# Weight-block preparation in the prologue of a fused conditioned-norm GLU kernel with fast 2x2 products and ternary down projection

A Trainium2 kernel in Tile, reviewed for correctness before it was run.

## The reference

~~~python
import numpy as np
import jax
import jax.numpy as jnp
def _softmax(x, axis=-1):
    return jax.nn.softmax(x, axis=axis)
def _gelu(x):
    return jax.nn.gelu(x, approximate=True)
def _silu(x):
    return jax.nn.silu(x)
def _sigmoid(x):
    return jax.nn.sigmoid(x)
def _layernorm(x, axis=-1, eps=1e-05):
    m = jnp.mean(x, axis=axis, keepdims=True)
    v = jnp.var(x, axis=axis, keepdims=True)
    return (x - m) / jnp.sqrt(v + eps)
def _scatter_add(tgt, idx, src, axis=0):
    return tgt.at[idx].add(src)
def _segment_sum(src, seg, n):
    return jax.ops.segment_sum(src, seg, n)
kernel_name = 'mk_cond_seq_d1_seqx_r2_8b4419'
def setup_inputs(seed: int=0):
    np.random.seed(seed)
    _w = jnp.asarray
    def _rec_inputs():
        import jax
        import jax.numpy as jnp
        _rk = jax.random.key(seed)
        x = -0.0003929 + 0.9999 * jax.random.normal(jax.random.fold_in(_rk, 1), (4, 1024, 512), jnp.float32)
        _lenS = 1024 - jax.random.randint(jax.random.fold_in(_rk, 7), (4,), 0, max(1, 1024 // 4) + 1, jnp.int32)
        _lenS2 = 1024 - jax.random.randint(jax.random.fold_in(_rk, 8), (4,), 0, max(1, 1024 // 4) + 1, jnp.int32)
        cond_256 = -0.0209273 + 1.04763 * jax.random.normal(jax.random.fold_in(_rk, 11), (4, 128), jnp.float32)
        return (x, cond_256)
    x, cond_256 = _rec_inputs()
    def _L0_cond_setup():
        import jax, jax.numpy as jnp
        import numpy as np
        EPS = 1e-06
        def act_quant(x):
            scale = 127.0 / jnp.clip(jnp.max(jnp.abs(x), axis=-1, keepdims=True), 1e-05, None)
            return jnp.clip(jnp.round(x * scale), -128.0, 127.0) / scale
        def weight_quant(w):
            scale = 1.0 / jnp.clip(jnp.mean(jnp.abs(w)), 1e-05, None)
            return jnp.clip(jnp.round(w * scale), -1.0, 1.0) / scale
        key = jax.random.key(seed)
        k0, k1, k2, k3, k4 = jax.random.split(key, 5)
        B, S, D, FF, C = (4, 2048, 512, 2048, 128)
        return {'x': jax.random.normal(k0, (B, S, D), jnp.float32), 'cond': jax.random.normal(k1, (B, C), jnp.float32), 'norm_w': jax.random.normal(k2, (D, C), jnp.float32) * 0.02, 'up_w': jax.random.normal(k3, (2 * FF, D), jnp.float32) * 0.02, 'down_w': jax.random.normal(k4, (D, FF), jnp.float32) * 0.02}
    _L0_cond_all = _L0_cond_setup()
    _L0_cond_in = {k: v for k, v in _L0_cond_all.items() if k in ('norm_w', 'up_w', 'down_w')}
    del _L0_cond_all
    return {'x': x, 'cond_256': cond_256, 'L0_cond_norm_w': _L0_cond_in['norm_w'], 'L0_cond_up_w': _L0_cond_in['up_w'], 'L0_cond_down_w': _L0_cond_in['down_w']}
def reference(x, cond_256, L0_cond_norm_w, L0_cond_up_w, L0_cond_down_w):
    import jax
    import jax.numpy as jnp
    def _L0_cond_ref(x, cond, norm_w, up_w, down_w):
        import jax, jax.numpy as jnp
        import numpy as np
        EPS = 1e-06
        def act_quant(x):
            scale = 127.0 / jnp.clip(jnp.max(jnp.abs(x), axis=-1, keepdims=True), 1e-05, None)
            return jnp.clip(jnp.round(x * scale), -128.0, 127.0) / scale
        def weight_quant(w):
            scale = 1.0 / jnp.clip(jnp.mean(jnp.abs(w)), 1e-05, None)
            return jnp.clip(jnp.round(w * scale), -1.0, 1.0) / scale
        scale = cond @ norm_w.T + 1.0
        ms = jnp.mean(x * x, axis=-1, keepdims=True)
        h = x * (scale[:, None, :] * jax.lax.rsqrt(ms + EPS))
        u = h @ up_w.T
        val, gate = jnp.split(u, 2, axis=-1)
        h = val * jax.nn.gelu(gate, approximate=False)
        hq = h + jax.lax.stop_gradient(act_quant(h) - h)
        wq = down_w + jax.lax.stop_gradient(weight_quant(down_w) - down_w)
        y = hq @ wq.T
        return y + x
    x = _L0_cond_ref(x, cond_256, L0_cond_norm_w, L0_cond_up_w, L0_cond_down_w)
    return x
_drawn_inputs = setup_inputs
def setup_inputs(seed=0):
    import zlib
    import numpy as np
    out = dict(_drawn_inputs(seed))
    spreads = {}
    factors = {}
    for name, (base, spread) in spreads.items():
        noise = np.random.default_rng([zlib.crc32(name.encode()), seed]).standard_normal(out[name].shape)
        drawn = base * np.exp(spread * noise) if base else spread * noise
        out[name] = jnp.asarray(drawn.astype(out[name].dtype))
    for name, factor in factors.items():
        out[name] = (out[name] * factor).astype(out[name].dtype)
    return out
~~~

## The kernel before

This version read memory that it had not written, or went out of bounds:

~~~text
RuntimeError: Attempt to read data for sbuf tensor sg_0_92 (id: 19) accessed memory that's uninitialized
~~~

~~~python
from contextlib import ExitStack
import concourse.bass as bass
import concourse.tile as tile
from concourse import bass_isa, mybir
from concourse.masks import make_identity
from concourse._compat import with_exitstack
F32 = mybir.dt.float32
F16 = mybir.dt.float16
BF16 = mybir.dt.bfloat16
I32 = mybir.dt.int32
AF = mybir.ActivationFunctionType
ALU = mybir.AluOpType
AX = mybir.AxisListType
PSUM = bass.MemoryType.PSUM
P = 128
EXPONENT = 0x7F800000
MAGIC = 1.5 * 2.0**23
EPS = 1e-6
W_UP = 2.0**12
X_UP = 2.0**8
C_ALL = 7
SX = {0: 0, 1: 1, 4: 2, 5: 3, 6: 4}
SY = {3: 0, 2: 1}
@with_exitstack
def glu_quant_kernel(
    ctx: ExitStack,
    tc: tile.TileContext,
    x: bass.AP,
    cond: bass.AP,
    norm_w: bass.AP,
    up_w: bass.AP,
    down_w: bass.AP,
    out: bass.AP,
):
    nc = tc.nc
    PE, ACT, DVE, POOL, SP = nc.tensor, nc.scalar, nc.vector, nc.gpsimd, nc.sync
    B, S, D = x.shape
    C = cond.shape[1]
    FF = down_w.shape[1]
    TOK = 512
    HALF = D // 2
    NA = TOK // P
    NK = D // P
    NJ = FF // P
    xf = x.flatten_outer_dims()
    of = out.flatten_outer_dims()
    xv = xf.rearrange("(b h a r) d -> b a r h d", b=B, h=2, a=NA)
    G = P // B
    cpool = ctx.enter_context(tc.tile_pool(name="const", bufs=1))
    sm = ctx.enter_context(tc.tile_pool(name="small", bufs=2))
    wpool = ctx.enter_context(tc.tile_pool(name="work", bufs=2))
    psum = ctx.enter_context(tc.tile_pool(name="psum", bufs=2, space=PSUM))
    ident = cpool.tile([P, P], F32, name="ident")
    neghalf = cpool.tile([P, 4], F32, name="neghalf")
    DVE.memset(neghalf, -0.5)
    one = cpool.tile([P, 1], F32, name="one")
    DVE.memset(one, 1.0)
    ones = one.to_broadcast([P, P])
    R = cpool.tile([P, 2, NA * 2048], F32, name="R")
    M_AT = NA * C_ALL * HALF
    NSLOT = NJ + 2
    H = cpool.tile([P, NSLOT, 2, TOK], F32, name="H")
    wd = cpool.tile([P, NJ, D], BF16, name="wd")
    SXY = cpool.tile([P, 2, 7, 2, HALF], F16, name="SXY")
    s_dram = tc.dram_tile([NJ, P, 7 * 2 * HALF], F16, name="s_dram")
    eye_dram = tc.dram_tile([P * (P + 1)], F32, name="eye_dram")
    eye = H[:, 8, 0, : P + 1]
    DVE.memset(eye, 0.0)
    DVE.memset(eye[:, 0:1], 1.0)
    warm = H[:, 9, 0].bitcast(F16)[:, :TOK]
    DVE.memset(warm, 0.0)
    ACT.dma_start(out=eye_dram.rearrange("(p c) -> p c", p=P), in_=eye)
    ACT.dma_start(out=ident, in_=eye_dram[: P * P].rearrange("(p c) -> p c", p=P))
    rows_dram = tc.dram_tile([P, D], F32, name="rows_dram")
    def t_view(b):
        v = R[:, b % 2].bitcast(F16)[:, : NA * C_ALL * 2 * HALF]
        return v.rearrange("p (a c l k t) -> p a c l k t", a=NA, c=C_ALL, l=2, k=2)
    def q_view(b):
        v = R[:, b % 2].bitcast(BF16)
        return v.rearrange("p (h j t) -> p h j t", h=2, j=NJ)
    def m_view(b, h):
        return R[:, b % 2, M_AT + TOK * h : M_AT + TOK * (h + 1)]
    XP = R[:, 0, 0:4096].bitcast(F16)
    XP = XP.rearrange("p (l k t) -> p l k t", l=2, k=NK)
    S_more = R[:, 0, 4096 : 4096 + 7 * HALF].bitcast(F16).rearrange(
        "p (c w f) -> p c w f", c=7, w=2
    )
    A21 = R[:, 0, 6144 : 6144 + 768].bitcast(F16).rearrange("p (n w f) -> p n w f", n=3, w=2)
    def s_tile(g):
        if g >= NJ:
            return SXY[:, (g + 1) % 2]
        return S_more if g % 3 == 2 else SXY[:, g % 3]
    def h_slots(g, n=1):
        s = g % NSLOT
        return H[:, s : s + n]
    def pow2_floor(t):
        ti = t.bitcast(I32)
        DVE.tensor_scalar(ti, ti, EXPONENT, None, ALU.bitwise_and)
    def bank(tag, bufs, shape=None, name=None):
        return psum.tile(shape or [P, TOK], F32, name=name or tag, tag=tag, bufs=bufs)
    def po_bank(name, shape=None):
        return bank("po", 3, shape, name)
    condT = cpool.tile([P, B], F32, name="condT")
    scT = cpool.tile([P, NK, B], F32, name="scT")
    dx = cpool.tile([P, B], F32, name="dx")
    ux = cpool.tile([P, B], F32, name="ux")
    nw = R[:, 1, 0:512].rearrange("p (k c) -> p k c", k=NK)
    nwT = R[:, 1, 512:1024]
    cg = R[:, 1, 1024:1152].rearrange("p (b o) -> p b o", b=B)
    junk = R[:, 1, 2048:4096].rearrange("p (n d) -> p n d", d=D)
    cn = sm.tile([B, C], F32, name="cn", bufs=1)
    def cond_load():
        SP.dma_start(out=nw, in_=norm_w.rearrange("(k p) c -> p k c", p=P))
        SP.dma_start(out=cn, in_=cond)
    def cond_prep():
        pc = bank("E", 2, [P, B], "pc")
        PE.transpose(pc, cn, ident[:B, :B])
        DVE.tensor_copy(condT, pc)
        pt = bank("E", 2, [P, D], "pt")
        for k in range(NK):
            PE.transpose(pt[:, k * P : (k + 1) * P], nw[:, k, :], ident)
        ACT.copy(nwT, pt)
    def cond_scale():
        pq = bank("A", 2, [P, NK, B], "pq")
        for k in range(NK):
            PE.matmul(pq[:, k, :], nwT[:, k * P : (k + 1) * P], condT, start=True, stop=True)
        DVE.tensor_scalar(scT, pq, 1.0, None, ALU.add)
    def cond_largest():
        mx = sm.tile([P, B], F32, name="mx", bufs=1)
        DVE.tensor_reduce(
            mx, scT.rearrange("p k b -> p b k"), AX.X, ALU.max, apply_absolute_value=True
        )
        pm = bank("A", 2, [B, P], "pm")
        PE.transpose(pm, mx, ident)
        return pm
    def cond_range(pm):
        d4 = sm.tile([B, 1], F32, name="d4", bufs=1)
        DVE.tensor_reduce(d4, pm, AX.X, ALU.max)
        DVE.tensor_scalar(d4, d4, 1e-30, None, ALU.max)
        pow2_floor(d4)
        dg = sm.tile([B, B], F32, name="dg", bufs=1)
        DVE.tensor_scalar(dg, ident[:B, :B], d4, 1.0 / X_UP, ALU.mult, ALU.mult)
        pd = bank("A", 2, [P, B], "pd")
        PE.matmul(pd, ones[:B, :], dg, start=True, stop=True)
        DVE.tensor_copy(dx, pd)
        DVE.reciprocal(ux, dx)
        DVE.tensor_scalar(scT[:, :, 0], scT[:, :, 0], ux[:, 0:1], None, ALU.mult)
    def cond_rows():
        DVE.tensor_copy(cg, condT.rearrange("p (b o) -> p b o", o=1).to_broadcast([P, B, G]))
        pq = po_bank("pq_rows")
        PE.matmul(pq, cg.rearrange("p b o -> p (b o)"), nwT, start=True, stop=True)
        rows = junk[:, 0]
        DVE.tensor_scalar(rows, pq, 1.0, None, ALU.add)
        SP.dma_start(out=rows_dram, in_=rows)
    def cond_load_scale(b):
        sc = wpool.tile([P, D], F32, name=f"sc_{b}", tag="sc", bufs=1)
        for n in range(P // G):
            SP.dma_start(out=sc[n * G : (n + 1) * G, :], in_=rows_dram[b * G : (b + 1) * G, :])
        return sc
    def cond_bring(b, sc):
        DVE.tensor_scalar(sc, sc, ux[:, b : b + 1], None, ALU.mult)
    sw = cpool.tile([P, NJ, 2], F32, name="sw")
    sg0 = sm.tile([P, NJ, 2], F32, name="sg_0", tag="sg")
    up_v = up_w.rearrange("(t j p) d -> j p t d", t=2, p=P)
    W_SLOT = {1: 12, 2: 13, 0: 14}
    iv = {}
    pw = {}
    def wn(j):
        return H[:, W_SLOT[j % 3]]
    def wf(j):
        return H[:, 15 + j % 2].rearrange("p t (n f) -> p (t n) f", n=2)
    sf = H[:, 17].rearrange("p t (n f) -> p (t n) f", n=2)
    def w_load(j):
        for t in (1, 0):
            SP.dma_start(out=wn(j)[:, t], in_=up_v[j][:, t])
    def w_range(j, t0=0, t1=2):
        t = slice(t0, t1)
        am = sm.tile([P, 2], F32, name=f"wam_{j}_{t0}", tag="wam")[:, t]
        DVE.tensor_reduce(am, wn(j)[:, t], AX.X, ALU.max, apply_absolute_value=True)
        DVE.tensor_scalar(am, am, 1e-30, None, ALU.max)
        pow2_floor(am)
        DVE.tensor_scalar(sw[:, j, t], am, 1.0 / W_UP, None, ALU.mult)
        if j not in iv:
            iv[j] = sm.tile([P, 2], F32, name=f"iv_{j}", tag="iv", bufs=3)
        DVE.reciprocal(iv[j][:, t], sw[:, j, t])
    def w_gain(j):
        DVE.tensor_scalar(sg0[:, j, :], sw[:, j, :], dx[:, 0:1], None, ALU.mult)
    def w_scale(j, ts=(1, 0), eng=POOL):
        for t in ts:
            w = wn(j)[:, t]
            eng.tensor_scalar(w, w, iv[j][:, t : t + 1], 1.0, ALU.mult, ALU.mult)
    def w_turn(j, banks=None, ts=(1, 0)):
        if j not in pw:
            pw[j] = banks or [po_bank(f"pw_{j}_{t}") for t in (1, 0)]
        for t in ts:
            n = 1 - t
            for k in range(NK):
                PE.transpose(
                    pw[j][n][:, k * P : (k + 1) * P], wn(j)[:, t, k * P : (k + 1) * P], ident
                )
    def a_parts(j):
        s = s_tile(j)
        return s[:, 0:2], A21[:, j % 3], s[:, 5]
    def w_high(j, ts=(1, 0)):
        gate, a21, a22 = a_parts(j)
        g, v = (p.rearrange("p (n f) -> p n f", n=2) for p in pw[j])
        if 1 in ts:
            ACT.copy(gate[:, :, 0], g)
        if 0 in ts:
            ACT.copy(a21[:, 0], v[:, 0])
            ACT.copy(a22[:, 0], v[:, 1])
    def w_low(j, ts=(1, 0)):
        gate, a21, a22 = a_parts(j)
        g, v = (p.rearrange("p (n f) -> p n f", n=2) for p in pw[j])
        if 1 in ts:
            DVE.tensor_tensor(gate[:, :, 1], g, gate[:, :, 0], ALU.subtract)
        if 0 in ts:
            DVE.tensor_tensor(a21[:, 1], v[:, 0], a21[:, 0], ALU.subtract)
            DVE.tensor_tensor(a22[:, 1], v[:, 1], a22[:, 0], ALU.subtract)
    def w_evac(j):
        for n in range(2):
            ACT.copy(wf(j)[:, 2 * n : 2 * n + 2].rearrange("p n f -> p (n f)"), pw[j][n])
    def s_sums(j):
        a11, a12, a21, a22 = (wf(j)[:, n] for n in range(4))
        POOL.tensor_tensor(sf[:, 0], a21, a22, ALU.add)
        POOL.tensor_tensor(sf[:, 2], a11, a21, ALU.subtract)
        POOL.tensor_tensor(sf[:, 1], sf[:, 0], a11, ALU.subtract)
        POOL.tensor_tensor(sf[:, 3], a12, sf[:, 1], ALU.subtract)
    def s_parts(j):
        s = s_tile(j)
        return (s[:, 2:5], sf[:, 0:3]), (s[:, 6:7], sf[:, 3:4])
    def s_high(j):
        for s, f in s_parts(j):
            ACT.copy(s[:, :, 0], f)
    def s_low(j, eng):
        for s, f in s_parts(j):
            eng.tensor_tensor(s[:, :, 1], f, s[:, :, 0], ALU.subtract)
    def s_spill(j):
        SP.dma_start(out=s_dram[j], in_=s_tile(j).rearrange("p c w f -> p (c w f)"))
    CUT = 5 * 2 * HALF
    def s_load_x(g):
        s = s_tile(g)[:, 0:5].rearrange("p c w f -> p (c w f)")
        SP.dma_start(out=s, in_=s_dram[g % NJ, :, :CUT])
    def s_load_y(g):
        s = s_tile(g)[:, 5:7].rearrange("p c w f -> p (c w f)")
        SP.dma_start(out=s, in_=s_dram[g % NJ, :, CUT:])
    wmean = cpool.tile([P, 1], F32, name="wmean")
    wsc = cpool.tile([P, 1], F32, name="wsc")
    wsum = cpool.tile([P, 2 * NK], F32, name="wsum")
    HF = FF // 2
    ND = 2 * NK
    def d_part(n):
        return R[:, 1, n * HF : (n + 1) * HF]
    def d_load(n):
        c, u = n // 2, n % 2
        SP.dma_start(out=d_part(n), in_=down_w[c * P : (c + 1) * P, u * HF : (u + 1) * HF])
    def d_sum(n):
        jk = wpool.tile([P, HF], BF16, name=f"djk_{n}", tag="gm", bufs=1)
        ACT.activation(jk, d_part(n), AF.Abs, accum_out=wsum[:, n : n + 1])
    def d_total():
        part = sm.tile([P, 1], F32, name="wpart", bufs=1)
        DVE.tensor_reduce(part, wsum, AX.X, ALU.add)
        pm = po_bank("pmean", [P, 1])
        PE.matmul(pm, ones, part, start=True, stop=True)
        DVE.tensor_scalar(wmean, pm, 1.0 / (D * FF), 1e-5, ALU.mult, ALU.max)
        DVE.reciprocal(wsc, wmean)
    def d_round(n):
        dn = d_part(n)
        DVE.tensor_scalar(dn, dn, wsc, 1.0, ALU.mult, ALU.min)
        DVE.tensor_scalar(dn, dn, -1.0, MAGIC, ALU.max, ALU.add)
    def d_put(n):
        c, u = n // 2, n % 2
        tn = wpool.tile([P, HF], BF16, name=f"tn_{n}", tag="gm", bufs=1)
        ACT.activation(tn, d_part(n), AF.Copy, bias=-MAGIC)
        SP.dma_start_transpose(wd[:, u * NJ // 2 : (u + 1) * NJ // 2, c * P : (c + 1) * P], tn)
    def rsqrt(ssq, rs):
        DVE.tensor_scalar(ssq, ssq, 1.0 / D, EPS, ALU.mult, ALU.add)
        POOL.tensor_tensor(rs, ssq, neghalf[:, : rs.shape[-1]], ALU.pow)
    class Tokens:
        def __init__(self, b, a, at=None, nx_at=None):
            self.b, self.a = b, a
            if at is None:
                self.xn = wpool.tile([P, 2, D], F32, name=f"xn_{b}_{a}", tag="xn", bufs=1)
                self.xt = wpool.tile([P, 4, HALF], F32, name=f"xt_{b}_{a}", tag="xt", bufs=1)
            else:
                v = h_slots(at, 2)
                self.xn = v[:, 0]
                self.xt = v[:, 1].rearrange("p h (n d) -> p (h n) d", n=2)
            self.nx_at = nx_at
        def load(self):
            SP.dma_start(out=self.xn, in_=xv[self.b, self.a])
        def norm(self):
            b, a = self.b, self.a
            jk = self.xt.rearrange("p (h n) d -> p h (n d)", h=2)
            ssq = sm.tile([P, 2], F32, name=f"ssq_{b}_{a}", tag="ssq")
            self.rs = sm.tile([P, 2], F32, name=f"rs_{b}_{a}", tag="rs")
            for h in range(2):
                ACT.activation(
                    jk[:, h], self.xn[:, h], AF.Square, accum_out=ssq[:, h : h + 1]
                )
            rsqrt(ssq, self.rs)
        def scale(self, sc):
            xn, xt = self.xn, self.xt
            for h in range(2):
                if self.b == 1:
                    r = self.rs[:, h : h + 1]
                    DVE.scalar_tensor_tensor(xn[:, h], xn[:, h], r, sc, ALU.mult, ALU.mult)
                    continue
                ACT.activation(xn[:, h], xn[:, h], AF.Copy, scale=self.rs[:, h : h + 1])
                POOL.tensor_tensor(xn[:, h], xn[:, h], sc, ALU.mult)
            if self.b > 1:
                self.sums()
        def sums(self):
            xn, xt = self.xn, self.xt
            b11, b21 = xn[:, 0, :HALF], xn[:, 0, HALF:]
            b12, b22 = xn[:, 1, :HALF], xn[:, 1, HALF:]
            POOL.tensor_tensor(xt[:, 3], b22, b12, ALU.subtract)
            POOL.tensor_tensor(xt[:, 1], b12, b11, ALU.subtract)
            POOL.tensor_tensor(xt[:, 2], xt[:, 3], b11, ALU.add)
            POOL.tensor_tensor(xt[:, 0], b21, xt[:, 2], ALU.subtract)
        def parts(self):
            nx = self.nx
            return [
                (nx[:, 0:2], self.xn[:, 0].rearrange("p (c d) -> p c d", c=2)),
                (nx[:, 2:3], self.xn[:, 1:2, HALF:]),
                (nx[:, 3:7], self.xt),
            ]
        def high(self):
            if self.nx_at is None:
                self.nx = wpool.tile(
                    [P, C_ALL, 2, HALF], F16, name=f"nx_{self.b}_{self.a}", tag="nx", bufs=1
                )
            else:
                v = h_slots(self.nx_at, 2).bitcast(F16).rearrange("p s h t -> p (s h t)")
                self.nx = v[:, : C_ALL * 2 * HALF].rearrange(
                    "p (c l d) -> p c l d", c=C_ALL, l=2
                )
            for n, f in self.parts():
                ACT.copy(n[:, :, 0], f)
        def low(self, eng):
            for n, f in self.parts():
                eng.tensor_tensor(n[:, :, 1], f, n[:, :, 0], ALU.subtract)
        def turn(self):
            SP.dma_start_transpose(
                t_view(self.b)[:, self.a].rearrange("p c l k t -> p (c l k) t"),
                self.nx.rearrange("p c l d -> p (c l d)"),
            )
    TERMS = [(w, 1 - w, k) for w in (1, 0) for k in range(2)] + [(0, 0, k) for k in range(2)]
    def product(c, g, ps, start, stop):
        s = s_tile(g)[:, SX[c] if c in SX else 5 + SY[c]]
        s = s.rearrange("p w (k f) -> p w k f", k=2)
        tv = t_view(g // NJ)
        o = ps.rearrange("p (a t) -> p a t", t=P)
        for n, (w, l, k) in enumerate(TERMS):
            PE.matmul(
                o, s[:, w, k, :], tv[:, :, c, l, k, :],
                start=start and n == 0, stop=stop and n == len(TERMS) - 1,
                skip_group_check=True,
            )
    def plain(j, t, h, ps):
        gate, a21, a22 = a_parts(j)
        a = [gate[:, 0], gate[:, 1]] if t else [a21, a22]
        a = [v.rearrange("p w (k f) -> p w k f", k=2) for v in a]
        terms = [(w, 1 - w, k) for k in range(NK) for w in (1, 0)]
        high = [(0, 0, k) for k in range(NK)]
        terms = high + terms if j < 2 else terms + high
        for n, (w, l, k) in enumerate(terms):
            PE.matmul(
                ps, a[k // 2][:, w, k % 2, :], XP[:, l, k, h * TOK : (h + 1) * TOK],
                start=n == 0, stop=n == len(terms) - 1,
            )
    sg = {0: sg0}
    def gains(b):
        sg[b] = sm.tile([P, NJ, 2], F32, name=f"sg_{b}", tag="sg")
        DVE.tensor_scalar(sg[b], sw, dx[:, b : b + 1], None, ALU.mult)
    def gain(g, t):
        return sg[g // NJ][:, g % NJ, t : t + 1]
    def h_half(g, h):
        return h_slots(g)[:, 0, h]
    def nothing():
        pass
    def plain_half(j, h, between=nothing):
        pg = bank("A", 2, name=f"pg_{j}_{h}") if h else bank("B", 1, name=f"pg_{j}_{h}")
        plain(j, 1, h, pg)
        t1 = wpool.tile([P, TOK], F32, name=f"g_{j}_{h}", tag="t1")
        ACT.activation(t1, pg, AF.Gelu, scale=gain(j, 1))
        between()
        pv = bank("E", 2, name=f"pv_{j}_{h}")
        plain(j, 0, h, pv)
        DVE.scalar_tensor_tensor(h_half(j, h), pv, gain(j, 0), t1, ALU.mult, ALU.mult)
    live = {}
    def slot(g, x=nothing, y=nothing, z=nothing, middle=nothing, late=nothing):
        up = g < B * NJ
        prev = live.pop(g - 1, None)
        if up:
            cur = live[g] = {}
            cur["A"] = bank("A", 2, name=f"A_{g}")
            product(0, g, cur["A"], True, True)
            pb = bank("B", 1, name=f"B_{g}")
            ACT.copy(pb, cur["A"])
            cur["E"] = bank("E", 2, name=f"E_{g}")
            product(4, g, cur["E"], True, True)
            cur["v"] = wpool.tile([P, TOK], F32, name=f"v_{g}", tag="v")
            ACT.copy(cur["v"], cur["E"])
            product(1, g, pb, False, True)
            cur["t1"] = wpool.tile([P, TOK], F32, name=f"t1_{g}", tag="t1")
            ACT.activation(cur["t1"], pb, AF.Gelu, scale=gain(g, 1))
        if prev:
            product(3, g - 1, prev["A"], False, True)
            DVE.scalar_tensor_tensor(
                h_half(g - 1, 0), prev["A"], gain(g - 1, 0), prev["t1"], ALU.mult, ALU.mult
            )
        x()
        if up:
            product(5, g, cur["A"], False, True)
            cur["t2"] = wpool.tile([P, TOK], F32, name=f"t2_{g}", tag="t2")
            ACT.copy(cur["t2"], cur["A"])
        middle()
        y()
        if prev:
            product(2, g - 1, prev["E"], False, True)
            DVE.tensor_tensor(prev["t2"], prev["E"], prev["t2"], ALU.add)
            ACT.activation(prev["t2"], prev["t2"], AF.Gelu, scale=gain(g - 1, 1))
        if up:
            product(6, g, cur["A"], False, True)
            DVE.tensor_tensor(cur["v"], cur["A"], cur["v"], ALU.add)
        if prev:
            DVE.scalar_tensor_tensor(
                h_half(g - 1, 1), prev["v"], gain(g - 1, 0), prev["t2"], ALU.mult, ALU.mult
            )
        late()
        z()
    def pair_max(b, i, h):
        v = h_slots(b * NJ + 2 * i, 2)[:, :, h].rearrange("p j t -> p t j")
        m = m_view(b, h)
        if i == 0:
            return [lambda: DVE.tensor_reduce(m, v, AX.X, ALU.max, apply_absolute_value=True)]
        gm = []
        def largest():
            gm.append(wpool.tile([P, TOK], F32, name=f"gm_{b}_{i}_{h}", tag="gm", bufs=1))
            DVE.tensor_reduce(gm[0], v, AX.X, ALU.max, apply_absolute_value=True)
        return [largest, lambda: DVE.tensor_tensor(m, m, gm[0], ALU.max)]
    ready = sm.tile([P, 1], F32, name="ready", bufs=1)
    DVE.memset(ready, 0.0)
    def get_ready():
        POOL.partition_all_reduce(ready, ready, P, bass_isa.ReduceOp.max)
    def am_tile(b):
        return wpool.tile([P, 2 * TOK], F32, name=f"am_{b}", tag="am", bufs=1)
    def token_max(b, h, am):
        c = slice(h * TOK, (h + 1) * TOK)
        POOL.partition_all_reduce(am[:, c], m_view(b, h), P, bass_isa.ReduceOp.max)
    def token_scale(h, am):
        c = slice(h * TOK, (h + 1) * TOK)
        yield 0.5, lambda: DVE.tensor_scalar(
            am[:, c], am[:, c], 1e-5, 1.0 / 127.0, ALU.max, ALU.mult
        )
        def part(n):
            c = slice(n * P, (n + 1) * P)
            return lambda: DVE.reciprocal(am[:, c], am[:, c])
        for n in range(h * NA, (h + 1) * NA):
            yield 0.9, part(n)
    def token_undo(am, dq, h, pd=None):
        n = slice(h * NA, (h + 1) * NA)
        if pd is None:
            pd = po_bank(f"pdq_{h}", [P, NA])
        for a in range(NA):
            c = (h * NA + a) * P
            PE.matmul(
                pd[:, a : a + 1], am[0:1, c : c + P], one[0:1, :], start=True, stop=True
            )
        DVE.reciprocal(dq[:, n], pd)
        DVE.tensor_scalar(dq[:, n], dq[:, n], wmean, None, ALU.mult)
    def grid_of(b, i, h):
        return h_slots(b * NJ + 2 * i, 2)[:, :, h], q_view(b)[:, h, 2 * i : 2 * i + 2]
    def quant_scale(b, i, h, s):
        v, _ = grid_of(b, i, h)
        r = s[:, h * TOK : (h + 1) * TOK].rearrange("p (o t) -> p o t", o=1)
        DVE.tensor_tensor(v, v, r.to_broadcast([P, 2, TOK]), ALU.mult)
    def quant_round(b, i, h):
        v, q = grid_of(b, i, h)
        DVE.tensor_scalar(q, v, MAGIC, MAGIC, ALU.add, ALU.subtract)
    def quant_up(b, i, h):
        v, _ = grid_of(b, i, h)
        ACT.activation(v, v, AF.Copy, bias=MAGIC)
    def quant_down(b, i, h):
        v, q = grid_of(b, i, h)
        ACT.activation(q, v, AF.Copy, bias=-MAGIC)
    def rows_of(b, h, a):
        r = b * S + h * TOK + a * P
        return slice(r, r + P)
    def down_load(b, h, a):
        xr = wpool.tile([P, D], F32, name=f"xr_{b}_{h}_{a}", tag="xr")
        SP.dma_start(out=xr, in_=xf[rows_of(b, h, a), :])
        return xr
    def down_mm(b, h, a, po, js):
        q = q_view(b)
        for j in js:
            PE.matmul(
                po, q[:, h, j, a * P : (a + 1) * P], wd[:, j, :],
                start=j == 0, stop=j == NJ - 1,
            )
    def down_end(b, h, a, po, xr, dq):
        n = h * NA + a
        DVE.scalar_tensor_tensor(xr, po, dq[:, n : n + 1], xr, ALU.mult, ALU.add)
        SP.dma_start(out=of[rows_of(b, h, a), :], in_=xr)
    ctx.enter_context(tc.manual_schedule())
    start_t = sm.tile([P, 1], F32, name="start_t", bufs=1)
    ACT.activation(start_t, neghalf[:, 0:1], AF.Gelu)
    X0 = H[:, 4:8].rearrange("p s h d -> p (s h) d")
    def first_load(n):
        SP.dma_start(
            out=X0[:, n : n + 2],
            in_=xf[n * P : (n + 2) * P, :].rearrange("(s p) d -> p s d", p=P),
        )
    ssq0 = sm.tile([P, 8], F32, name="ssq0", bufs=1)
    rs0 = sm.tile([P, 8], F32, name="rs0", bufs=1)
    def first_sums(n):
        ACT.activation(junk[:, n % 4], X0[:, n], AF.Square, accum_out=ssq0[:, n : n + 1])
        DVE.scalar_tensor_tensor(
            junk[:, (n + 1) % 4], X0[:, n + 1], 1.0, X0[:, n + 1], ALU.mult, ALU.mult,
            accum_out=ssq0[:, n + 1 : n + 2],
        )
    def rsqrt_newton(t, y):
        z = sm.tile([P, NA], F32, name="newton", bufs=1)
        DVE.tensor_scalar(t, t, 1.0 / D, EPS, ALU.mult, ALU.add)
        DVE.tensor_scalar(
            y.bitcast(I32), t.bitcast(I32), 0x7FFFFFFF, 1, ALU.bitwise_xor, ALU.logical_shift_right
        )
        DVE.tensor_scalar(y, y, 1.31 * 2.0**62, None, ALU.mult)
        for _ in range(3):
            DVE.tensor_tensor(z, y, y, ALU.mult)
            DVE.scalar_tensor_tensor(z, z, -0.5, t, ALU.mult, ALU.mult)
            DVE.scalar_tensor_tensor(y, z, 1.5, y, ALU.add, ALU.mult)
    def first_scale(n, eng):
        r = rs0[:, n : n + 1]
        if eng is ACT:
            ACT.activation(X0[:, n], X0[:, n], AF.Copy, scale=r)
        else:
            eng.tensor_scalar(X0[:, n], X0[:, n], r, 1.0, ALU.mult, ALU.mult)
    def first_turn(n, pts):
        for k in range(NK):
            c = (n % NA) * P
            PE.transpose(pts[k][:, c : c + P], X0[:, n, k * P : (k + 1) * P], ident)
    def first_high(h, k, pt):
        c = slice(h * TOK, (h + 1) * TOK)
        ACT.activation(XP[:, 0, k, c], pt, AF.Copy, scale=scT[:, k, 0:1])
    def first_low(h, k, pt):
        c = slice(h * TOK, (h + 1) * TOK)
        DVE.scalar_tensor_tensor(
            XP[:, 1, k, c], pt, scT[:, k, 0:1], XP[:, 0, k, c], ALU.mult, ALU.subtract
        )
    def keep_warm(n):
        pz = bank("A", 2, name="pz")
        for i in range(n):
            PE.matmul(pz, warm[:, :P], warm, start=True, stop=True)
    first_load(0)
    cond_load()
    first_load(2)
    w_load(0)
    first_load(4)
    w_load(1)
    first_load(6)
    w_load(2)
    keep_warm(10)
    for n in (0, 2):
        first_sums(n)
    cond_prep()
    keep_warm(2)
    rsqrt_newton(ssq0[:, 0:4], rs0[:, 0:4])
    cond_scale()
    keep_warm(2)
    pm = cond_largest()
    ptx = [po_bank(f"ptx_0_{k}") for k in range(3)] + [bank("B", 1, name="ptx_0_3")]
    w_range(0, 1, 2)
    for n in range(NA):
        first_scale(n, ACT)
    cond_range(pm)
    for n in range(NA):
        first_turn(n, ptx)
    w_scale(0, (1,), DVE)
    w_turn(0, [bank("E", 2, name=f"pw_0_{t}") for t in (1, 0)], (1,))
    first_high(0, 0, ptx[0])
    w_high(0, (1,))
    w_low(0, (1,))
    first_low(0, 0, ptx[0])
    w_range(0, 0, 1)
    w_scale(0, (0,))
    w_gain(0)
    for k in range(1, NK):
        first_high(0, k, ptx[k])
        first_low(0, k, ptx[k])
    w_turn(0, ts=(0,))
    w_high(0, (0,))
    w_low(0, (0,))
    w_range(1)
    w_gain(1)
    w_scale(1)
    for n in (4, 6):
        first_sums(n)
    w_evac(0)
    plain_half(0, 0)
    rsqrt(ssq0[:, 4:8], rs0[:, 4:8])
    for n in range(4, 8):
        first_scale(n, ACT if n % 2 else POOL)
    w_turn(1)
    w_high(1)
    w_low(1)
    w_evac(1)
    w_load(3)
    plain_half(1, 0)
    ptx = [po_bank(f"ptx_1_{k}") for k in range(3)] + [bank("B", 1, name="ptx_1_3")]
    for n in range(NA, 2 * NA):
        first_turn(n, ptx)
    for k in range(NK):
        first_high(1, k, ptx[k])
        first_low(1, k, ptx[k])
    w_load(4)
    w_range(2)
    w_gain(2)
    w_scale(2)
    plain_half(0, 1)
    D_LOAD = {0: (4, 5), 1: (6, 7), 2: (0, 1), 3: (2, 3)}
    D_SUM = {1: (4, 5), 2: (6, 7), 3: (0, 1), 4: (2, 3)}
    D_ROUND = {5 + n: n for n in range(ND)}
    PAIRS = {3: [(0, 0), (0, 1)], 4: [(1, 0), (1, 1)], 14: [(6, 0), (6, 1)]}
    for n in range(8):
        PAIRS[6 + n] = [(2 + n // 2, n % 2)]
    TOKENS = {6: 0, 8: 1, 10: 2, 12: 3}
    toks = {}
    def first_batch(j, sc):
        if j + 4 < NJ:
            w_load(j + 4)
        for n in D_LOAD.get(j, ()):
            d_load(n)
        if j in TOKENS:
            t = toks[j] = toks[j + 1] = Tokens(1, TOKENS[j])
            t.load()
        if j - 2 in TOKENS:
            toks[j - 2].turn()
        t = toks.get(j)
        odd = t is not None and j not in TOKENS
        if j + 1 < NJ:
            s_sums(j + 1)
        if odd:
            t.sums()
        if j + 3 < NJ:
            w_range(j + 3)
            w_gain(j + 3)
            w_scale(j + 3)
        plain_half(j, 0)
        for i, h in PAIRS.get(j, ()):
            for f in pair_max(0, i, h):
                f()
        if j + 1 < NJ:
            s_high(j + 1)
            s_low(j + 1, POOL)
            s_spill(j + 1)
        if j + 2 < NJ:
            w_turn(j + 2)
            w_high(j + 2)
            w_low(j + 2)
            w_evac(j + 2)
        plain_half(j, 1)
        if j == 5:
            d_total()
        if t and not odd:
            t.norm()
        if t and not odd:
            t.scale(sc)
        for n in D_SUM.get(j, ()):
            d_sum(n)
        if j - 1 in D_ROUND:
            d_put(D_ROUND[j - 1])
        if odd:
            t.high()
            t.low(DVE)
        if j in D_ROUND:
            d_round(D_ROUND[j])
        if j in (NJ - 3, NJ - 1):
            s_load_x(NJ + (j - NJ + 3) // 2)
            s_load_y(NJ + (j - NJ + 3) // 2)
    for n in D_LOAD[0] + D_LOAD[1]:
        d_load(n)
    s_sums(0)
    s_high(0)
    s_low(0, POOL)
    s_spill(0)
    cond_rows()
    w_turn(2)
    w_high(2)
    w_low(2)
    plain_half(1, 1)
    w_load(5)
    w_range(3)
    w_gain(3)
    w_scale(3)
    s_sums(1)
    s_high(1)
    s_low(1, POOL)
    s_spill(1)
    w_evac(2)
    w_turn(3)
    w_high(3)
    w_low(3)
    w_evac(3)
    for n in D_SUM[1]:
        d_sum(n)
    for j in range(2, NJ):
        if j == 4:
            sc = cond_load_scale(1)
            cond_bring(1, sc)
        first_batch(j, sc if j >= 4 else None)
    PIECES = [
        (0, 0), (0, 1), (1, 0), (1, 1), (2, 0), (3, 0), (4, 0), (5, 0), (6, 0), (2, 1), (7, 0),
        (3, 1), (4, 1), (5, 1), (6, 1), (7, 1),
    ]
    BY_VECTOR = {(0, 0), (0, 1), (1, 0), (4, 0), (6, 0), (7, 0), (7, 1)}
    DOWN = {7: 1, 8: 1, 9: 1, 10: 1, 11: 2, 12: 2}
    SLOT_US = 9.07
    TILE_US = 3.45
    OWN_US = 3.0
    class Filler:
        def __init__(self):
            self.items = []
        def add(self, slot, cost, f, due=None):
            self.items.append((slot, cost, f, due))
        def run(self, now, budget):
            n = 0
            while n < len(self.items):
                slot, cost, f, due = self.items[n]
                assert due is None or now <= due, (now, due)
                if slot > now or (cost > budget and due != now):
                    n += 1
                    if slot <= now:
                        break
                    continue
                del self.items[n]
                budget -= cost
                f(now)
            return budget
    AFTER = {"x": "y", "y": "z"}
    def after(now, n=1):
        j, p = now
        for _ in range(n):
            j, p = (j, AFTER[p]) if p in AFTER else (j + 1, "x")
        return j, p
    def add_pair(dve, act, b, i, h, at, then=None):
        steps = pair_max(b, i, h)
        for n, f in enumerate(steps):
            def go(now, f=f, last=n == len(steps) - 1):
                f()
                if last and then:
                    then(now)
            dve.add(at, 1.25 if n == 0 else 0.72, go)
    def add_pieces(dve, act, b, s, pieces, at):
        for i, h in pieces:
            slot = min(2 * i + 2, 6 if h == 0 else 8)
            def go(now, i=i, h=h, slot=slot):
                quant_scale(b, i, h, s)
                if (i, h) in BY_VECTOR:
                    quant_round(b, i, h)
                else:
                    act.add(after(now), 1.05, lambda now: quant_up(b, i, h), (slot, "y"))
                    act.add(after(now), 1.05, lambda now: quant_down(b, i, h), (slot, "y"))
            cost = 1.29 + (0.8 if (i, h) in BY_VECTOR else 0)
            dve.add(at, cost, go, (slot, "z" if (i, h) in BY_VECTOR else "x"))
    state = {}
    for b in range(1, B):
        dve, act = Filler(), Filler()
        gains(b)
        am = am_tile(b - 1)
        dq = state[b - 1] = sm.tile([P, 2 * NA], F32, name=f"dq_{b}", tag="dq")
        last_pair = NJ // 2 - 1
        for h in range(2):
            add_pair(
                dve, act, b - 1, last_pair, h, (0, "xz"[h]),
                lambda now, h=h: token_max(b - 1, h, am),
            )
        for h in range(2):
            for cost, f in token_scale(h, am):
                dve.add((1, "x"), cost, lambda now, f=f: f())
        add_pieces(dve, act, b - 1, am, PIECES, (2, "x"))
        for i in range(NJ // 2 - 1):
            for h in range(2):
                add_pair(dve, act, b, i, h, (2 * i + 3, "x"))
        steps = {}
        if b + 1 < B:
            sc = cond_load_scale(b + 1)
            bring = lambda b=b, sc=sc: cond_bring(b + 1, sc)
            steps[1, "z"] = [(bring, (0.4, 0))]
            p0 = b * NJ + 12
            plan = [
                (None, p0, ((6, "z"), (7, "x"), (7, "y"), (9, "y"), (10, "x"), (10, "z"))),
                (p0 + 4, None, ((9, "y"), (10, "x"), (10, "y"), (11, "y"), (12, "x"), (12, "x"))),
                (None, None, ((10, "y"), (11, "x"), (11, "y"), (13, "x"), (13, "y"), (13, "z"))),
                (p0 + 2, p0 + 4, ((9, "z"), (12, "x"), (12, "y"), (13, "z"), (14, "x"), (14, "y"))),
            ]
            for a, (at, nx_at, places) in enumerate(plan):
                def make(a=a, at=at, nx_at=nx_at, b=b):
                    toks[a] = Tokens(b + 1, a, at, nx_at)
                    toks[a].load()
                fs = [
                    make,
                    lambda a=a: toks[a].norm(),
                    lambda a=a, sc=sc: toks[a].scale(sc),
                    lambda a=a: toks[a].high(),
                    lambda a=a: toks[a].low(DVE),
                    lambda a=a: toks[a].turn(),
                ]
                costs = ((0, 0), (0, 1.6), (0, 1.5), (0, 2.1), (2.6, 0), (0, 0))
                for place, f, c in zip(places, fs, costs):
                    steps.setdefault(place, []).append((f, c))
        for j in range(NJ):
            g = b * NJ + j
            downs = [(n // NA, n % NA) for n in range(2 * NA)]
            done = sum(v for k, v in DOWN.items() if k < j)
            downs = downs[done : done + DOWN.get(j, 0)] if b + 1 < B else []
            xrs = [down_load(b - 1, h, a) for h, a in downs]
            pos = []
            left = SLOT_US + TILE_US * len(downs) - OWN_US + 0.4
            mine = {p: [sum(c[e] for _, c in steps.get((j, p), ())) for e in range(2)] for p in "xyz"}
            left -= sum(mine[p][0] for p in "xyz")
            act_left = {"x": 2.7, "y": 2.2 if downs else 1.1, "z": 0}
            def run(p):
                nonlocal left
                for f, _ in steps.get((j, p), ()):
                    f()
                if p == "x":
                    cap = min(left, 3.9 - mine["x"][0] - (0 if downs else mine["y"][0]))
                    left -= cap - dve.run((j, p), cap)
                elif p == "z":
                    left = dve.run((j, p), left)
                if p != "z":
                    act.run((j, p), act_left[p] - mine[p][1])
            def middle():
                for h, a in downs:
                    pos.append(po_bank(f"po_{b}_{h}_{a}"))
                    down_mm(b - 1, h, a, pos[-1], range(NJ))
            def late():
                for (h, a), xr, po in zip(downs, xrs, pos):
                    down_end(b - 1, h, a, po, xr, dq)
            if j == 5:
                for h in range(2):
                    token_undo(am, dq, h)
            if j == NJ - 1:
                get_ready()
            elif b == 1 and j == 0:
                get_ready()
            slot(g, lambda: run("x"), lambda: run("y"), lambda: run("z"), middle, late)
            if g + 2 < B * NJ and (g + 2 >= NJ + 2):
                s_load_x(g + 2)
            if g + 1 < B * NJ and (g + 1 >= NJ + 2):
                s_load_y(g + 1)
        assert not act.items and not dve.items, (b, dve.items, act.items)
    b = B - 1
    am = am_tile(b)
    dq = sm.tile([P, 2 * NA], F32, name="dq_end", tag="dq")
    last = NJ // 2 - 1
    old = [(n // NA, n % NA) for n in range(2 * NA)]
    XO = SXY.rearrange("p s c w f -> p (s c w f)").bitcast(F32)
    OLD_AT = {2: 1792, 3: 2304, 4: 2816, 5: 0, 6: 512}
    old_x = {}
    def old_load(n):
        if n in OLD_AT:
            xr = XO[:, OLD_AT[n] : OLD_AT[n] + D]
            SP.dma_start(out=xr, in_=xf[rows_of(b - 1, *old[n]), :])
        else:
            xr = down_load(b - 1, *old[n])
        old_x[n] = xr
    def old_tile(n):
        h, a = old[n]
        name = f"po_{b}_{h}_{a}"
        po = bank({3: "E", 5: "A", 7: "E"}[n], 2, name=name) if n in (3, 5, 7) else po_bank(name)
        down_mm(b - 1, h, a, po, range(NJ))
        return lambda: down_end(b - 1, h, a, po, old_x[n], state[b - 1])
    for n in range(5):
        old_load(n)
    ends = [old_tile(0)]
    def half_max(h):
        for f in pair_max(b, last, h):
            f()
        token_max(b, h, am)
    def first_half():
        half_max(0)
        ends.append(old_tile(1))
    slot(B * NJ, x=first_half, z=lambda: half_max(1))
    def half_steps(h):
        for _, f in token_scale(h, am):
            yield f
        for i in range(NJ // 2):
            yield lambda i=i: quant_scale(b, i, h, am)
            if i % 3 == 2:
                yield lambda i=i: quant_round(b, i, h)
            else:
                def rounds(i=i):
                    quant_up(b, i, h)
                    quant_down(b, i, h)
                yield rounds
    XR = R[:, (b - 1) % 2, 0 : 2 * NA * D].rearrange("p (n d) -> p n d", d=D)
    def last_loads():
        for n in range(2 * NA):
            SP.dma_start(out=XR[:, n], in_=xf[rows_of(b, n // NA, n % NA), :])
    work = list(half_steps(0))
    per = -(-len(work) // (2 * NA - 3))
    for n in range(2, 2 * NA):
        if n == 2:
            for i in (5, 6):
                old_load(i)
        ends.pop(0)()
        ends.append(old_tile(n))
        if n == NA:
            old_load(2 * NA - 1)
            last_loads()
        for f in work[:per]:
            f()
        del work[:per]
    for f in work + ends:
        f()
    pdq = bank("B", 1, [P, 2 * NA], name="pdq_end")
    work = list(half_steps(1))
    for h in range(2):
        token_undo(am, dq, h, pdq[:, h * NA : (h + 1) * NA])
        if h == 0:
            pos = [bank(tag, 2, name=f"po_end_0_{tag}{n}") for tag in "AE" for n in range(2)]
        else:
            pos = [po_bank(f"po_end_1_{a}") for a in range(3)] + [bank("A", 2, name="po_end_1_3")]
        cut = NJ - 4
        for j in range(0, cut, 2):
            for a in range(NA):
                down_mm(b, h, a, pos[a], (j, j + 1))
            for f in work[:4]:
                f()
            del work[:4]
        for f in work:
            f()
        work = []
        for a in range(NA):
            down_mm(b, h, a, pos[a], range(cut, NJ))
            down_end(b, h, a, pos[a], XR[:, h * NA + a], dq)
_INS = ["x", "cond_256", "L0_cond_norm_w", "L0_cond_up_w", "L0_cond_down_w"]
_OUTS = [((4, 1024, 512), "float32")]
def kernel(**inputs):
    import numpy as _np
    import concourse.bacc as _bacc
    import concourse.tile as _tile
    from concourse import mybir as _mybir
    from concourse.bass_utils import run_bass_kernel_spmd as _run
    nc = _bacc.Bacc("TRN2", target_bir_lowering=False, num_devices=1)
    arrays, args = {}, []
    for name in _INS:
        a = _np.ascontiguousarray(inputs[name])
        arrays[f"in_{name}_dram"] = a
        args.append(nc.dram_tensor(f"in_{name}_dram", a.shape, _mybir.dt.from_np(a.dtype), kind="ExternalInput").ap())
    for i, (shape, dtype) in enumerate(_OUTS):
        dt = _mybir.dt.from_np(_np.dtype(dtype))
        args.append(nc.dram_tensor(f"out_{i}_dram", shape, dt, kind="ExternalOutput").ap())
    with _tile.TileContext(nc) as tc:
        glu_quant_kernel(tc, *args)
    r = _run(nc, [arrays], core_ids=[0])
    got = tuple(r.results[0][f"out_{i}_dram"] for i in range(len(_OUTS)))
    return got[0]
~~~

## The change

The first batch prepares up-projection weight blocks several trips ahead. Each block is loaded, scaled by a power of two, transposed, split into two fp16 halves, combined into Strassen-type sums and spilled to DRAM for the later batches. Blocks whose preparation would fall before the loop's first trip are handled by hand in the prologue. The change gives block 4 its range, gain and scaling there, so that `sw`, `sg0` and the weights in `wn(4)` are ready before `first_batch(2)` transposes it.

~~~diff
--- before.py
+++ after.py
@@ -702,8 +702,11 @@
     w_turn(3)
     w_high(3)
     w_low(3)
     w_evac(3)
+    w_range(4)
+    w_gain(4)
+    w_scale(4)
     for n in D_SUM[1]:
         d_sum(n)
     for j in range(2, NJ):
         if j == 4:
~~~

## The check

The check is the build for the chip, then a run in the instruction-level simulator with its race detector on. The run must end, and the outputs must be finite and agree with the reference within bounds. The ways it can end:

A. it passes
B. a data race: two accesses to the same memory (SBUF, PSUM or DRAM) that nothing orders, a PSUM bank conflict among them
C. a semaphore race: a wait that different increments can meet, or an increment or clear that is not ordered with a wait and can change what the wait sees
D. deadlock or hang: instructions wait on each other for ever, whether the build finds the cycle, the simulator stops, or the run times out
E. NaN or inf turns up in an output or on the way
F. wrong values: finite, but they differ from the reference by more than the check allows
G. a read of memory that was never written or still holds another tile's data, or an access out of bounds
H. the build refuses the kernel: no space, an operand or instruction that the hardware rules do not allow, or a check of the builder such as low-precision accumulation
I. the chip stops the program with an error

## The review, before the run

**The reported fault.** `first_batch(j)` runs `w_range(j + 3)`, `w_gain(j + 3)` and `w_scale(j + 3)`, and the loop starts at j=2, so it covers blocks 5 to 15. The prologue covered 0, 1, 2 and 3. Block 4 was missing, and `gain(4, 1)` read an unwritten part of `sg0`. The three new calls close that gap.

**Order of the new calls.** `wn(4)` is `H[:, 12]`. `w_load(4)` comes after `w_turn(1)`, the last reader of block 1 in that slot. `w_turn(4)` runs in `first_batch(2)`, after the new `w_scale(4)`. `w_load(7)` takes slot 12 again in `first_batch(3)`. This is safe.

**Small tiles.** `iv_4` is the fifth user of a tag with 3 buffers and needs only `iv_1`, last read by `w_scale(1)`. `wam` has 2 buffers with short lives. No new slot cycle appears.

**PSUM.** Tags E 2, A 2, B 1 and po 3 make 8 banks. The new calls use none. The seed `ACT.copy(pb, cur["A"])` followed by `product(1, g, pb, False, True)` relies on written-bits already set in bank B. The earlier `pg_{j}_0` groups wrote all 512 columns there, so they are set.

**Reuse of R and H.** The turns into `t_view(1)` at j=8, 10, 12, 14 end at columns 1792, 3584, 5376 and 7168. By then `d_put` has consumed parts through 1, 3, 5 and 7. H slots 12, 13 and 14 receive `h_half` at j=12, 13 and 14, after `w_turn(13)`, `w_turn(14)` and `w_turn(15)` in trips 11, 12 and 13. Both are safe.

**Other work the loop does ahead.** Every look-ahead needs the same count:

- `w_load(j + 4)` covers 6 to 15, and the prologue has 0 to 5. Complete.
- `w_turn(j + 2)`, `w_high`, `w_low` and `w_evac` cover 4 to 15, and the prologue has 0 to 3. Complete.
- `d_load` and `d_sum` cover all eight parts before `d_total()` at j=5. Complete.
- `s_sums(j + 1)`, `s_high`, `s_low` and `s_spill` cover 3 to 15. The prologue has `s_sums(0)` through `s_spill(0)` and `s_sums(1)` through `s_spill(1)`. Block 2 has none.

The last line does not close. The prologue goes from `s_spill(1)` to `w_evac(2)`, `w_turn(3)` and on to the loop, whose first trip calls `s_sums(3)`. `wf(2)` is `H[:, 15]`. It is evacuated, never read, and overwritten by `w_evac(4)` in that trip. The only writer of `s_dram` is `SP.dma_start(out=s_dram[j], ...)` in `s_spill`, so 15 of the 16 slabs are written and `s_dram[2]` is not.

**Who reads that slab.** In batch 0, `plain(2, ...)` uses only `gate`, `a21` and `a22`, so nothing shows there. In batch 1, g=16 and g=17 use slabs 0 and 1, loaded at j=13 and j=15. At the end of trip g=16, `s_load_x(g + 2)` is `s_load_x(18)`, which reads `s_dram[18 % 16, :, :CUT]`, that is slab 2. `s_load_y(18)` follows one trip later, and g=34 and g=50 would read it again.

The read is of DRAM bytes that nothing wrote. Tile sees one partly written tile and has no reason to refuse the build. The simulator should stop on the DMA read. If it let the copy through, NaN would reach `product(0, 18, ...)` on the PE.

The earlier run stopped at `plain_half(4, ...)`, before any batch-1 load, so it could not expose this gap.

**Least trust.** The prologue's missing `s_sums(2)`, `s_high(2)`, `s_low(2, POOL)` and `s_spill(2)`, read by `s_load_x(18)`.

Chances: A 4%, B 2%, C 1%, D 2%, E 9%, F 3%, G 77%, H 1%, I 1%.

Forecast: G

## The result

The version produced NaN or inf.

~~~text
NonfiniteError: s_dram_78 has 327680 nan elements, 100%
~~~

## The repair

A later version passed the same check. Against the failing version:

~~~diff
--- before.py
+++ after.py
@@ -700,6 +700,10 @@
     s_spill(1)
     w_evac(2)
     w_turn(3)
+    s_sums(2)
+    s_high(2)
+    s_low(2, POOL)
+    s_spill(2)
     w_high(3)
     w_low(3)
     w_evac(3)
~~~

## Why

**The fault.** Slab 2 of `s_dram` is never written, and batch 1 loads it.

The only writer is `SP.dma_start(out=s_dram[j], in_=s_tile(j).rearrange("p c w f -> p (c w f)"))` in `s_spill`. The prologue calls `s_spill(0)` and `s_spill(1)`. The loop `for j in range(2, NJ)` calls `s_spill(j + 1)` where `j + 1 < NJ`, so its first trip, j=2, spills block 3 and trip j=14 spills block 15. The blocks spilled are 0, 1 and 3 to 15: fifteen slabs of sixteen. `w_evac(2)` fills `wf(2)`, but no `s_sums(2)` reads it.

**Why batch 0 does not notice.** `plain(2, ...)` takes only `gate`, `a21` and `a22` from `a_parts(2)`. `w_high(2)` and `w_low(2)` write all of these.

**How the message arises.** Batch 1 starts at g=16. After that trip's `slot(g, ...)`, the test `g + 2 >= NJ + 2` is 18 >= 18, so `s_load_x(18)` runs. Its source is `s_dram[g % NJ, :, :CUT]`, which is slab 18 % 16 = 2.

`CUT = 5 * 2 * HALF` is 5 · 2 · 256 = 2560, and over 128 partitions that is 327680 elements. This is exactly the count in `s_dram_78 has 327680 nan elements, 100%`. A load by `s_load_y` would cover 128 · 1024 = 131072. The simulator fills unwritten memory with NaN, so an unwritten slab shows as all NaN. The stop came on the source of this load. The message does not show NaN going any further.

**What the change under review did.** `w_range(4)`, `w_gain(4)` and `w_scale(4)` neither cause nor touch this fault. They fill the block-4 part of `sg0` that the earlier run found unwritten. The load of slab 18 % 16 goes into `SXY[:, 1]`, which g=16 also uses, so it follows products of batch 1. The run thus got past the up-projection products of batch 0. The spill of block 2 was already missing in the version before, which stopped too early to show it.

**The repair.** All four added lines belong to it:

- `s_sums(2)` reads `wf(2)`, which `w_evac(2)` has just filled, and writes `sf`.
- `s_high(2)` and `s_low(2, POOL)` write parts 2 to 4 and part 6 of `s_tile(2)`. `w_high(2)` and `w_low(2)` had written parts 0, 1 and 5, so all seven are now complete.
- `s_spill(2)` writes the slab.

The place is sound. `wf(2)` is `H[:, 15]`, next overwritten by `w_evac(4)` in trip j=2. `S_more` is next taken by `w_high(5)`, in trip j=3. The repair supplies the values the later batches need, so it is a cure, and the check passed with it. A lone `s_spill(2)` would have read parts 2 to 4 and 6 of `S_more`, which nothing had written by then (not run).

**Not settled.** The message names neither the slab nor the instruction. Slab 2 follows from the count of spills, the size of the load and the repair. What the outputs would have held had the run continued is not shown.

## On a chip

Yes: the load would bring in whatever bytes that part of DRAM already held, and batches 1, 2 and 3 would each use them for block 2, at g=18, 34 and 50. The results would be wrong, or non-finite if the bytes happened to be so. This rests on the code; nothing shown says what unwritten HBM contains.

## The review in hindsight

The review named the cause, the unwritten slab and the first reader, `s_load_x(18)`, but chose G while the result is E. The step that found the fault was listing each look-ahead call with the blocks the prologue covers and those the loop covers; only the row for `s_sums` to `s_spill` had a hole.

The letter went wrong at "The simulator should stop on the DMA read. If it let the copy through, NaN would reach `product(0, 18, ...)` on the PE." It did stop at that read, but the review expected such a stop to be reported as an uninitialised read, and that NaN would count only after passing the DMA. The earlier message spoke of an "sbuf tensor", whereas `s_dram` comes from `tc.dram_tile`, so that wording was no evidence for a DRAM source. With unwritten memory filled with NaN, a check of the DMA's source for finite values gives E at the same instruction. E got only 9%.

## What to carry to other kernels

When a loop works several blocks ahead and a prologue covers the start, list for every look-ahead call the blocks each side handles, and require the whole range without a hole. Do this for all the calls when one of them is found missing: the first missing block stopped the run before the second could show. A buffer written in one phase and read in a later one needs its writes counted against the indices of the later reads. In these runs an unwritten SBUF read was reported as uninitialised, while an unwritten DRAM slab appeared as NaN.
